# A change to a kernel

A Trainium2 kernel in raw Bass. Each change is traced through the code before it is run; then its result is given, and at the end why.

## The inputs

The reference program's inputs, by name, type and shape:

~~~text
x: float32 [8, 128, 512]
ctx_4096: float32 [8, 128, 512]
mask_BxSxS2_bk0: bool [8, 128, 128]
L0_attn_Wq: float32 [512, 512]
L0_attn_Wk: float32 [128, 512]
L0_attn_Wv: float32 [128, 512]
L0_attn_Wo: float32 [512, 512]
L0_xattn_position_bias: float32 [32, 128, 128]
L0_xattn_ln_weight: float32 [512]
L0_xattn_w_q: float32 [4096, 512]
L0_xattn_w_k: float32 [4096, 512]
L0_xattn_w_v: float32 [4096, 512]
L0_xattn_w_out: float32 [512, 4096]
L0_ffn_W_base: float32 [512, 512]
L0_ffn_b_base: float32 [512]
L0_ffn_lora_A: float32 [16, 8, 512]
L0_ffn_lora_B: float32 [16, 512, 8]
L0_ffn_router_W: float32 [16, 512]
L0_ffn_router_b: float32 [16]
L0_ffn_domain_prior: float32 [16]
L0_ffn_active: int32 [4]
~~~

## The kernel

This version passes the check below. Parts that the changes do not touch are left out, as marked.

~~~python
from contextlib import ExitStack
from dataclasses import dataclass
from typing import Any, Callable
import numpy as np
import concourse.bass as bass
from concourse import mybir
ALU = mybir.AluOpType
ACT = mybir.ActivationFunctionType
AX_X = mybir.AxisListType.X
F32 = mybir.dt.float32
F32R = mybir.dt.float32r
I32 = mybir.dt.int32
U8 = mybir.dt.uint8
P = 128
B, T, D = 8, 128, 512
KC = D // P
# ... lines 17 to 23 left out
HALF = B // 2
# ... lines 25 to 31 left out
PARTS = ((0, 0), (0, 1), (1, 0))
NE = E * RK + E
EXPERT_INPUTS = ("wbase", "war", "wB", "b_base")
def gate(nc, spare):
    nc.vector.memset(spare, 0.0)
class Chain:
    def __init__(self, eng, sem, start):
        self.eng, self.sem, self.start, self.n = eng, sem, start, 0
# ... lines 40 to 62 left out
class Memory:
    def __init__(self, nc, whole):
# ... lines 65 to 70 left out
        self.xnT = split(left, whole, "xnT", [P, KC, B * T])
        self.acc = left(whole, "acc", [P, B, D])
        self.stage = left(whole, "stage", [P, KC * B * T])
        self.ident = left(whole, "ident", [P, P])
        self.spare = left(whole, "spare", [P, 4])
# ... lines 76 to 90 left out
        self.stx, self.mvx, self.rstx = (left(whole, "st_x", [P, B, 6]), left(whole, "mv_x", [P, B, 2]),
                                         left(whole, "rstd_x", [P, B]))
        self.sty, self.mvy, self.rsty = (left(whole, "st_y", [P, B, 6]), left(whole, "mv_y", [P, B, 2]),
                                         left(whole, "rstd_y", [P, B]))
        self.nmry = left(whole, "minus_mean_rstd", [P, B])
        with ExitStack() as first:
# ... lines 97 to 99 left out
            self.wout = split(left, first, "wout1", [P, KC, D])
            self.onT = split(left, first, "onT", [P, KC, T])
            self.y, self.x1, self.xn = (left(first, n, [P, D]) for n in ("y1", "x1", "xn"))
            self.on = left(first, "on", [P, H1, DH1])
            self.lnw = left(first, "lnw", [P, D])
            self.causal = left(first, "causal", [P, T])
            self.v1 = left(first, "v1", [P, 4, G1, DH1 + 1])
            self.wq = split(right, first, "wq1", [P, KC, D])
# ... lines 108 to 110 left out
            self.rot_a, self.rot_b, self.rot = (right(first, n, [P, D + KV1]) for n in ("rot_a", "rot_b", "rot"))
# ... lines 112 to 119 left out
        left(whole, "rest_of_k3T1", [P, D])
        self.at = split(left, whole, "at", [P, 2, HG, HALF * T])
        self.wo = split(left, whole, "wo", [P, HG, D])
        self.o_raw = left(whole, "o_raw", [P, HG, D])
# ... lines 124 to 130 left out
        def sem(name):
            return whole.enter_context(nc.semaphore(name))
# ... lines 133 to 143 left out
def self_attention(nc, a, sem, banks, mem):
    acc, stage, ident, spare, xnT = mem.acc, mem.stage, mem.ident, mem.spare, mem.xnT
# ... lines 146 to 150 left out
    on, onT, y, x1, xn = mem.on, mem.onT, mem.y, mem.x1, mem.xn
    minus_half, eps, mx, nmx, rs, st, mv, cols = (mem.half1, mem.eps1, mem.mx1, mem.nmx1, mem.rs, mem.st, mem.mv,
                                                  mem.cols)
    wq_raw = stage[:, 0:KC * D].rearrange("p (c n) -> p c n", c=KC)
    wkv_raw = stage[:, KC * D:KC * (D + 2 * KV1)].rearrange("p (c n) -> p c n", c=KC)
    wout_raw = acc[:, 0:KC, :]
# ... lines 157 to 175 left out
    s_y, s_bn, s_mv, s_r, s_x1, s_acc = (sem("a_" + n) for n in ("y", "bn", "mean_var", "inverse_roots", "x1", "acc"))
# ... lines 177 to 203 left out
    def gpsimd(pool):
# ... lines 205 to 210 left out
        def xT_lo(b):
            pool.wait_ge(s_xhi, b + 1)
            at_least(pool, s_q, b - 1)
            nc.gpsimd.tensor_tensor(xT[1][:, b % 2], xT_raw[:], f32(xT[0][:, b % 2]), ALU.subtract).then_inc(s_xlo, 1)
        def inverse_roots(b):
            link = Chain(pool, c_pool, 4 * b)
            pool.wait_ge(s_mv, b + 1)
            link.link(nc.gpsimd.tensor_tensor(cols[:, 0:1], mv[:, 1:2], eps[:], ALU.add))
            link.link(nc.gpsimd.tensor_tensor(cols[:, 0:1], cols[:, 0:1], minus_half[:], ALU.pow))
            link.link(nc.gpsimd.tensor_tensor(cols[:, 1:2], cols[:, 0:1], cols[:, 0:1], ALU.mult))
            nc.gpsimd.tensor_tensor(cols[:, 1:2], cols[:, 1:2], mv[:, 1:2], ALU.mult).then_inc(c_pool, 1)
            assert link.n == 3
            pool.wait_ge(c_pool, 4 * b + 4)
            nc.gpsimd.tensor_tensor(cols[:, 2:3], cols[:, 1:2], eps[:], ALU.add).then_inc(s_r, 1)
# ... lines 225 to 230 left out
        def step(t, j):
            if j % 2 == 0 and live(t - 2):
                n = (t - 2) * G1 + j
                pool.wait_ge(s_mx, n + 1)
                nc.gpsimd.tensor_tensor(sm[:, j % 2], sm[:, j % 2],
                                        mx[:, j % 2].rearrange("p (r one) -> p r one", one=1)
                                        .broadcast_to([P, R1, T]), ALU.subtract).then_inc(s_sub, 1)
            if j == 0 and live(t - 4):
                inverse_roots(t - 4)
            if j == (3 if t == 1 else 5) and live(t):
# ... lines 241 to 243 left out
                nc.gpsimd.tensor_tensor(rot[:], rot_a[:], rot_b[:], ALU.add).then_inc(s_rot, 1)
            if j == 7 and live(t):
                pool.wait_ge(s_hi3, t + 1)
                nc.gpsimd.tensor_tensor(q3[:, :, 2 * DH1:3 * DH1],
                                        rot[:, 0:D].rearrange("p (h d) -> p h d", d=DH1),
                                        q3[:, :, 0:DH1], ALU.subtract).then_inc(s_q3lo, 1)
            if j == 3 and live(t - 4):
                b = t - 4
                pool.wait_ge(s_x1, b + 1)
                nc.gpsimd.tensor_tensor(acc[:, b], x1[:], x1[:], ALU.add).then_inc(s_acc, 1)
# ... lines 254 to 258 left out
            if j == 7 and t == 2:
                pool.wait_ge(s_wo1, KC)
                nc.gpsimd.dma_start(acc[:], a["x"]).then_inc(s_res, 16)
                nc.gpsimd.dma_start(stage[:], a["cT"]).then_inc(s_stage, 16)
        return step
    def scalar(act):
# ... lines 265 to 268 left out
        def stack_copy(b, m, nth):
# ... lines 270 to 274 left out
            g = slice(4 * (m - 4), 4 * (m - 4) + 4)
# ... lines 276 to 287 left out
        def step(t, j):
# ... lines 289 to 305 left out
            if j == (6 if late(t) else 2) and live(t - 4):
                b = t - 4
                act.wait_ge(s_xnT, b + 1)
                nc.scalar.copy(xnT[0][:, :, b * T:(b + 1) * T],
# ... lines 310 to 319 left out
            if j == 6 and live(t):
                act.wait_ge(s_rot, t + 1)
                at_least(act, s_t3, 6 * t)
                nc.scalar.copy(k3[:, :, 0, 0:DH1].bitcast(F32R),
                               rot[:, D:D + KV1].rearrange("p (g d) -> p g d", d=DH1)).then_inc(s_khi, 1)
                nc.scalar.copy(q3[:, :, 0:2 * DH1].bitcast(F32R).rearrange("p h (two d) -> p h two d", two=2),
                               rot[:, 0:D].rearrange("p (h one d) -> p h one d", one=1, d=DH1)
                               .broadcast_to([P, H1, 2, DH1])).then_inc(s_hi3, 1)
        return step
    def vector(dve):
        dve.wait_ge(s_whi, 1)
        nc.vector.tensor_tensor(wkv[1][:], wkv_raw, f32(wkv[0][:]), ALU.subtract).then_inc(s_wkv, 1)
        for i in range(2):
            dve.wait_ge(s_whi, 2 + i)
            nc.vector.tensor_tensor(wq[1][:, 2 * i:2 * i + 2], wq_raw[:, 2 * i:2 * i + 2],
                                    f32(wq[0][:, 2 * i:2 * i + 2]), ALU.subtract).then_inc(s_wq, 1)
        dve.wait_ge(s_rope, 16)
        dve.wait_ge(s_fill, 1)
        def turn(ps, lo, n, tab):
# ... lines 339 to 344 left out
            nc.vector.tensor_tensor(ra, src, table(0, 0, DH1), ALU.mult)
            nc.vector.tensor_tensor(rb[:, :, 0:half], src[:, :, half:DH1], table(1, 0, half), ALU.mult)
            return nc.vector.tensor_tensor(rb[:, :, half:DH1], src[:, :, 0:half], table(1, half, DH1), ALU.mult)
        def normalise(b, i):
            o = o_bank[i][:, 0:HB * (DH1 + 1)].rearrange("p (h d) -> p h d", d=DH1 + 1)
            hs = slice(i * HB, (i + 1) * HB)
# ... lines 351 to 353 left out
            nc.vector.tensor_tensor(on[:, hs, :], o[:, :, 0:DH1],
                                    rs[:, hs].rearrange("p (h one) -> p h one", one=1)
                                    .broadcast_to([P, HB, DH1]), ALU.mult).then_inc(s_on, 1)
        def step(t, j):
            if live(t - 2):
# ... lines 359 to 361 left out
                gate(nc, spare[:, j % 2:j % 2 + 1])
                for r in range(R1):
                    ins = nc.vector.tensor_tensor_reduce(
                        sm[:, j % 2, r], SA[:, r * T:(r + 1) * T], causal[:], 1.0, MASKED,
                        ALU.add, ALU.max, mx[:, j % 2, r:r + 1])
                ins.then_inc(s_mx, 1)
                if j % 2 == 1:
                    dve.wait_ge(s_mx, n + 1)
                    nc.vector.tensor_scalar(nmx[:], mx[:, 1], -1.0, None, ALU.mult).then_inc(s_neg, 1)
            if j == 1 and live(t):
                dve.wait_ge(s_kv, t + 1)
                at_least(dve, s_rot, t)
                turn(KVB, D, KV1, 2)
# ... lines 375 to 377 left out
            if j == (2 if late(t) else 1) and live(t - 4):
# ... lines 379 to 381 left out
                nc.vector.tensor_scalar(x1[:], y[:], mv[:, 0:1], cols[:, 0:1], ALU.subtract, ALU.mult)\
                    .then_inc(s_x1, 1)
                dve.wait_ge(s_x1, b + 1)
                nc.vector.scalar_tensor_tensor(out=xn[:], in0=x1[:], scalar=cols[:, 3:4], in1=lnw[:],
                                               op0=ALU.mult, op1=ALU.mult).then_inc(s_xn, 1)
            if j == 3 and live(t - 3):
                normalise(t - 3, 1)
            if j == (7 if late(t) else 3) and live(t - 4):
                b = t - 4
                dve.wait_ge(s_xnhi, b + 1)
                nc.vector.tensor_tensor(xnT[1][:, :, b * T:(b + 1) * T],
                                        KVB[:].rearrange("p (c t) -> p c t", c=KC),
                                        f32(xnT[0][:, :, b * T:(b + 1) * T]), ALU.subtract).then_inc(s_xnlo, 1)
            if j == 4 and live(t):
                dve.wait_ge(s_q, t + 1)
                turn(QB, 0, D, 0).then_inc(s_rq, 1)
# ... lines 398 to 404 left out
            if t == 2:
                for c in WOUT_PIECES.get(j, ()):
                    dve.wait_ge(s_wohi, 1)
                    nc.vector.tensor_tensor(wout[1][:, c], wout_raw[:, c], f32(wout[0][:, c]), ALU.subtract)\
                        .then_inc(s_wo1, 1)
            if j == 5 and live(t - 3):
                b = t - 3
                dve.wait_ge(s_onhi, b + 1)
                nc.vector.tensor_tensor(onT[1][:], KVB[:].rearrange("p (c t) -> p c t", c=KC), f32(onT[0][:]),
                                        ALU.subtract).then_inc(s_onlo, 1)
            if j == 6 and live(t):
                dve.wait_ge(s_khi, t + 1)
                nc.vector.tensor_copy(k3[:, :, 0, 2 * DH1:3 * DH1], k3[:, :, 0, 0:DH1])
                nc.vector.tensor_tensor(k3[:, :, 0, DH1:2 * DH1],
                                        rot[:, D:D + KV1].rearrange("p (g d) -> p g d", d=DH1),
                                        k3[:, :, 0, 0:DH1], ALU.subtract).then_inc(s_k3a, 1)
# ... lines 421 to 424 left out
            if j == 7 and live(t - 3):
# ... lines 426 to 428 left out
                nc.vector.tensor_tensor(y[:], QB[:], acc[:, b], ALU.add).then_inc(s_y, 1)
                dve.wait_ge(s_y, b + 1)
                nc.vector.bn_stats(st[:], y[:]).then_inc(s_bn, 1)
                dve.wait_ge(s_bn, b + 1)
                gate(nc, spare[:, 2:3])
                nc.vector.bn_aggr(mv[:], st[:]).then_inc(s_mv, 1)
        return step
    def tensor(pe, kT_taken):
        def four(bank, blocks):
            for k, blk in enumerate(blocks):
                ins = nc.tensor.transpose(bank[:, k * T:(k + 1) * T], blk, ident[:])
            return ins
        def x_times(b, out, w, lo, n):
            return product(nc, out, [[(xT[p][:, b % 2, c, :], w[q][:, c, lo:lo + n]) for c in range(KC)]
                                     for p, q in PARTS])
# ... lines 444 to 519 left out
        def step(t, j):
# ... lines 521 to 542 left out
            if j == (0 if t == 1 else 2) and 0 < t < B:
                at_least(pe, s_y, t - 3)
                at_least(pe, s_rq, t)
                x_times(t, QB[:, 0:D // 2], wq, 0, D // 2)
            if j == (0 if t == 1 else 3) and 0 < t < B:
                x_times(t, QB[:, D // 2:D], wq, D // 2, D // 2).then_inc(s_q, 1)
# ... lines 549 to 569 left out
            if j == 6 and live(t - 3):
# ... lines 571 to 576 left out
                product(nc, QB[:], [[(onT[p][:, c, :], wout[q][:, c, :]) for c in range(KC)]
                                    for p, q in PARTS]).then_inc(s_wout, 1)
# ... lines 579 to 581 left out
def product(nc, out, parts, start=True):
    pairs = [p for part in parts for p in part]
    for i, (lhs, rhs) in enumerate(pairs):
        ins = nc.tensor.matmul(out, lhs, rhs, start=start and i == 0, stop=i == len(pairs) - 1)
    return ins
def layer(nc, a, sem, banks, mem, prev_a, out_d):
    with ExitStack() as ctx:
        xnT, acc, stage, ident, spare = mem.xnT, mem.acc, mem.stage, mem.ident, mem.spare
        cT, mask8, mask, qk_raw, v_raw, o_raw = mem.cT, mem.mask8, mem.mask, mem.qk_raw, mem.v_raw, mem.o_raw
        wqk, wv, wo, bias, bm, qT, kT, v = mem.wqk, mem.wv, mem.wo, mem.bias, mem.bm, mem.qT, mem.kT, mem.v
        sm, pr, prT, at = mem.sm, mem.pr, mem.prT[:, 0], mem.at
        mx, nmx, sums, rsum = mem.mx, mem.nmx, mem.sums, mem.rsum
        small, active, active_f, hit, prior_eps = mem.small, mem.active, mem.active_f, mem.hit, mem.prior_eps
        router_b, prior, iota = (small[n] for n in ("router_b", "prior", "iota"))
        count, logit0, minus_half, eps = mem.count, mem.logit0, mem.half2, mem.eps2
        logit, nmax, alpha, asum = mem.logit, mem.nmax, mem.alpha, mem.asum
        stx, mvx, rstx, sty, mvy, rsty, nmry = mem.stx, mem.mvx, mem.rstx, mem.sty, mem.mvy, mem.rsty, mem.nmry
        QB, KVB, TA, SA, SB_, PT1, O0, O1 = banks
        S = [SB_, PT1]
        PQ, PK, PT, PO = TA, QB, O1, KVB
        PX = [O0, SA]
        LAST = B + 2
        at0, views = 0, {}
        for name in EXPERT_INPUTS:
            n0 = a[name].shape[1]
            views[name] = stage[:, at0:at0 + n0]
            at0 += n0
        wb_raw = views["wbase"].rearrange("p (c n) -> p c n", c=KC)
        war_raw = views["war"].rearrange("p (c n) -> p c n", c=KC)
        wB, b_base = views["wB"], views["b_base"]
        wb = [cT[i][:, :, 0:D] for i in range(2)]
        war = [cT[i][:, :, D:D + NE] for i in range(2)]
        x2 = qk_raw[0][:].rearrange("p q c j -> p (q c j)").rearrange("p (i d) -> p i d", i=2)
        upool = qk_raw[1][:].rearrange("p q c j -> p (q c j)")
        u = upool[:, 0:2 * P].rearrange("p (i e r) -> p i e r", i=2, r=RK)
        uT = upool[:, 2 * P:4 * P]
        y2 = v_raw[:].rearrange("p c j -> p (c j)").rearrange("p (i d) -> p i d", i=2)
        first_v_raw = qk_raw[1][:].rearrange("p q c j -> p (q c j)").rearrange("p (c j) -> p c j", c=KC)
        first_qk1_raw = qk_raw[0][:]
        PIECES = 4
        def piece(ap, k):
# ... lines 623 to 628 stand in the diff
        e_bnx, e_mvx, e_vex, e_rx = sem("c_bn_x"), sem("c_mean_var_x"), sem("c_var_eps_x"), sem("c_rstd_x")
        e_bny, e_mvy, e_vey, e_pwy, e_ry = (sem("c_" + n) for n in ("bn_y", "mean_var_y", "var_eps_y", "rstd_y", "shift_y"))
        e_x2, e_xb, e_xt, e_xh, e_xl = (sem("c_" + n) for n in ("x2", "x2_bias", "x2_transposed", "x2T_hi", "x2T_lo"))
# ... lines 632 to 637 stand in the diff
        s_mask = sem("b_mask")
        s_qk_in = [sem(f"b_qk{i}_in") for i in range(HG)]
        s_v_in, s_o_in, s_bias_in = sem("b_v_in"), sem("b_o_in"), sem("b_bias_in")
        s_wqk_h = [sem(f"b_wqk{i}_hi") for i in range(HG)]
        s_wqk = [sem(f"b_wqk{i}") for i in range(HG)]
        s_wv_h, s_wv = sem("b_wv_hi"), sem("b_wv")
        s_wo_h, s_wo = sem("b_wo_hi"), sem("b_wo")
        s_bm = sem("b_bias_mask")
        s_q, s_k, s_qT, s_kT = sem("b_q"), sem("b_k"), sem("b_qT"), sem("b_kT")
        s_v, s_vc = sem("b_v"), sem("b_v_copied")
        s_s, s_nm, s_e, s_p = sem("b_scores"), sem("b_negmax"), sem("b_exp"), sem("b_probs")
        s_t, s_prT, s_pv = sem("b_probs_transposed"), sem("b_prT"), sem("b_pv")
        s_ah, s_al = sem("b_at_hi"), sem("b_at_lo")
        s_out, s_acc = sem("b_out"), sem("b_acc")
        c_dve = sem("b_dve_chain")
        DVE_CHAIN = 3
        block = ctx.enter_context(nc.Block())
        def one(ap, g):
            return ap[bass.ds(g, 1)]
        def groups(eng, step):
            step(0, True, False)
            with eng.Fori(1, NG - 1) as g:
                step(g, False, False)
            step(NG - 1, False, True)
        def old_out(g, s, first):
            if first:
                return None
            return (B * (g - 1), B * (g - 1) + HALF, B * (g - 1) + HALF, B * g)[s]
        @block.sync
        def _(sp):
            def load_qk(i, g):
                sp.dma_start(qk_raw[i][:], one(a["wqk"], g)[:, :, i].rearrange("g p q c j -> p (g q) c j"))\
                    .then_inc(s_qk_in[i], 16)
            def load_v(g):
# ... lines 672 to 677 left out
            load_qk(0, 0)
            sp.dma_start(first_v_raw, one(a["wv"], 0).rearrange("g p c j -> p (g c) j")).then_inc(s_v_in, 16)
            for n0 in ("router_b", "prior", "iota"):
                sp.dma_start(small[n0][:], a[n0]).then_inc(e_small, 16)
            sp.dma_start(active[:], a["active"].partition_broadcast(P)).then_inc(e_act_in, 16)
            sp.wait_ge(s_wqk[0], 1)
            sp.dma_start(first_qk1_raw, one(a["wqk"], 0)[:, :, 1].rearrange("g p q c j -> p (g q) c j"))\
                .then_inc(s_qk_in[1], 16)
            sp.wait_ge(prev_a.s_s, B * G1)
            sp.dma_start(mask8[:], a["mask"]).then_inc(s_mask_in, 16)
            load_bias(0)
            sp.wait_ge(prev_a.s_xnT, B)
            load_o(0)
            sp.wait_ge(s_clo, PIECES)
            def next_group(g, between=None):
                sp.wait_ge(s_wv, g + 1)
                load_v(g + 1)
                sp.wait_ge(s_wqk[0], g + 1)
                load_qk(0, g + 1)
                sp.wait_ge(s_wqk[1], g + 1)
                load_qk(1, g + 1)
                if between is not None:
                    between()
                sp.wait_ge(s_wo, g + 1)
                load_o(g + 1)
                sp.wait_ge(s_bm, TILES * g + TILES)
                load_bias(g + 1)
            def load_experts():
                at = 0
                for name in EXPERT_INPUTS:
                    n = a[name].shape[1]
                    sp.dma_start(stage[:, at:at + n], a[name]).then_inc(s_experts_in, 16)
                    at += n
            next_group(0, load_experts)
# ... lines 712 to 718 stand in the diff
        def _(pool):
            def bias_mask(g, s, first):
                n = TILES * g + s
                if s == 0:
                    pool.wait_ge(s_bias_in, 16 * g + 16)
                if not first or s >= 2:
                    pool.wait_ge(s_nm, n - 1)
                nc.gpsimd.tensor_tensor(bm[:, s % 2], mask[:, HALF * (s // HG):HALF * (s // HG + 1), :],
                                        bias[:, s % HG:s % HG + 1, :].broadcast_to([P, HALF, T]), ALU.add)\
                    .then_inc(s_bm, 1)
            def rstd_x(p):
                pool.wait_ge(e_mvx, 2 * p + 2)
                nc.gpsimd.tensor_tensor(rstx[:, 2 * p:2 * p + 2], mvx[:, 2 * p:2 * p + 2, 1], eps[:], ALU.add)\
                    .then_inc(e_vex, 1)
                pool.wait_ge(e_vex, p + 1)
                nc.gpsimd.tensor_tensor(rstx[:, 2 * p:2 * p + 2], rstx[:, 2 * p:2 * p + 2], minus_half[:], ALU.pow)\
                    .then_inc(e_rx, 1)
            def add_bias(b):
                pool.wait_ge(e_x2, b + 1)
                nc.gpsimd.tensor_tensor(acc[:, b], x2[:, b % 2], b_base, ALU.add).then_inc(e_xb, 1)
            def rstd_y(b):
                pool.wait_ge(e_mvy, b + 1)
                nc.gpsimd.tensor_tensor(rsty[:, b:b + 1], mvy[:, b, 1:2], eps[:, 0:1], ALU.add).then_inc(e_vey, 1)
                pool.wait_ge(e_vey, b + 1)
                nc.gpsimd.tensor_tensor(rsty[:, b:b + 1], rsty[:, b:b + 1], minus_half[:, 0:1], ALU.pow)\
                    .then_inc(e_pwy, 1)
                pool.wait_ge(e_pwy, b + 1)
                nc.gpsimd.tensor_scalar(nmry[:, b:b + 1], mvy[:, b, 0:1], rsty[:, b:b + 1], -1.0, ALU.mult, ALU.mult)\
                    .then_inc(e_ry, 1)
            nc.gpsimd.memset(eps[:], LN_EPS)
            nc.gpsimd.memset(minus_half[:], -0.5).then_inc(e_half, 1)
            pool.wait_ge(e_half, 1)
            step_a = prev_a.gpsimd(pool)
            def hi_c(k):
# ... lines 753 to 803 left out
        def _(act):
# ... lines 805 to 846 left out
            def hi_x2(b):
                act.wait_ge(e_xt, b + 1)
                nc.scalar.copy(xnT[0][:, :, b * T:(b + 1) * T], XT[b % 2][:].rearrange("p (c t) -> p c t", c=KC))\
# ... lines 850 to 853 left out
            def copy_uT(p):
                act.wait_ge(e_ut, p + 1)
                nc.scalar.copy(uT, UT[:, 0:2 * T]).then_inc(e_uc, 1)
            def last_norm(b):
                act.wait_ge(e_ry, b + 1)
                nc.scalar.activation(acc[:, b], y2[:, b % 2], ACT.Identity, bias=nmry[:, b:b + 1],
                                     scale=rsty[:, b:b + 1]).then_inc(e_o, 1)
            def step(g, first, last):
                for s in range(TILES):
# ... lines 863 to 890 left out
                    if s == 1 and last:
                        act.wait_ge(s_experts_in, 16 * len(EXPERT_INPUTS))
                        act.wait_ge(s_k, TILES * NG - 2)
                        for c in range(KC):
                            nc.scalar.copy(wb[0][:, c], wb_raw[:, c]).then_inc(e_wbh, 1)
# ... lines 896 to 907 left out
                            nc.scalar.activation(hit[:, 0:1], mem.half1[:], ACT.Exp).then_inc(e_lp, 1)
                        copy_k(n + 1, s + 1)
                    if not (last and s == TILES - 1):
                        copy_prT(n - 1, False)
                    b = (HALF + 2 * s) % B
                    c = 2 * n + HALF
                    has_v = not (last and s in (1, 3))
                    used = (None if first else TILES * g) if s < 2 else TILES * g + 2
                    if last and s == 2:
                        b, c, used = B - 2, B * NG - 2, TILES * g
                    if has_v:
                        copy_v(c, b, used)
                    at_hi(n - 1, (s - 1) % TILES, old_out(g, s, first))
                    if has_v:
                        copy_v(c + 1, b + 1, used)
                if last:
                    n = TILES * NG
                    copy_prT(n - 1, False)
                    at_hi(n - 1, TILES - 1, B * (NG - 1))
                    for b in range(4):
                        hi_x2(b)
                    exp_alpha(0)
                    exp_alpha(1)
                    copy_uT(0)
                    hi_x2(4)
                    hi_x2(5)
                    copy_uT(1)
                    exp_alpha(2)
                    hi_x2(6)
                    hi_x2(7)
                    last_norm(0)
                    last_norm(1)
                    exp_alpha(3)
                    copy_uT(2)
# ... lines 942 to 948 stand in the diff
                nc.scalar.copy(v[:, b:b + 2, :].rearrange("p b n -> p (b n)"), PQ[:]).then_inc(s_vc, 2)
            step_a = prev_a.scalar(act)
            for t in range(LAST):
                for j in range(G1):
                    step_a(t, j)
                    if t == LAST - 1 and j == 2:
                        copy_q(0, 0)
                    if t == LAST - 1 and j == 4:
                        copy_k(0, 0)
                    if t == LAST - 1 and j == 6:
                        copy_two_v(0)
            step_a(LAST, 0)
            step_a(LAST, 1)
            copy_two_v(2)
            step_a(LAST, 2)
            groups(act, step)
        @block.vector
        def _(dve):
            def lo(parts, raw, s_h, s_done, count):
                dve.wait_ge(s_h, count)
                nc.vector.tensor_tensor(parts[1][:], raw[:], f32(parts[0][:]), ALU.subtract).then_inc(s_done, 1)
            def masked_scores(n, s, first, link):
                dve.wait_ge(s_s, n + 1)
                dve.wait_ge(s_bm, n + 1)
                if not first or s >= 2:
                    dve.wait_ge(s_e, n - 1)
                gate(nc, spare[:, s % 2:s % 2 + 1])
                for k in range(HALF):
                    ins = nc.vector.tensor_tensor_reduce(sm[:, s % 2, k], S[s % 2][:, k * T:(k + 1) * T],
                                                         bm[:, s % 2, k], 1.0, FLOOR, ALU.add, ALU.max,
                                                         mx[:, s % 2, k:k + 1])
                link.link(ins)
                nc.vector.tensor_scalar(nmx[:, s % 2], mx[:, s % 2], -1.0, None, ALU.mult).then_inc(s_nm, 1)
            def normalise(n, s, link):
# ... lines 983 to 985 left out
                nc.vector.tensor_tensor(pr[:, s % 2], pr[:, s % 2],
                                        rsum[:, s % 2].rearrange("p (b one) -> p b one", one=1)
                                        .broadcast_to([P, HALF, T]), ALU.mult).then_inc(s_p, 1)
            def at_lo(n, s):
                dve.wait_ge(s_ah, n + 1)
                nc.vector.tensor_tensor(at[1][:, s // HG, s % HG], PO[:], f32(at[0][:, s // HG, s % HG]),
                                        ALU.subtract).then_inc(s_al, 1)
            def accumulate(n, j, b):
                dve.wait_ge(s_out, 2 * n - HALF + j + 1)
                dve.wait_ge(s_acc, 2 * n - HALF)
                nc.vector.tensor_tensor(acc[:, b], acc[:, b], PX[b % 2][:], ALU.add).then_inc(s_acc, 1)
            def stats_x(b):
                dve.wait_ge(s_acc, B * (NG - 1) + b + 1)
                nc.vector.bn_stats(stx[:, b], acc[:, b]).then_inc(e_bnx, 1)
                dve.wait_ge(e_bnx, b + 1)
                gate(nc, spare[:, 2:3])
                nc.vector.bn_aggr(mvx[:, b], stx[:, b]).then_inc(e_mvx, 1)
            def norm_x(b):
                dve.wait_ge(e_rx, b // 2 + 1)
                if b >= 2:
                    dve.wait_ge(e_xt, b - 1)
                    dve.wait_ge(e_xb, b - 1)
                nc.vector.tensor_scalar(x2[:, b % 2], acc[:, b], mvx[:, b, 0:1], rstx[:, b:b + 1], ALU.subtract,
                                        ALU.mult).then_inc(e_x2, 1)
            def lo_x2(b):
                tok = slice(b * T, (b + 1) * T)
                dve.wait_ge(e_xh, b + 1)
                nc.vector.tensor_tensor(xnT[1][:, :, tok], XT[b % 2][:].rearrange("p (c t) -> p c t", c=KC),
                                        f32(xnT[0][:, :, tok]), ALU.subtract).then_inc(e_xl, 1)
# ... lines 1015 to 1018 left out
            def soft(p):
# ... lines 1020 to 1022 left out
                link.link(nc.vector.tensor_tensor(logit[:], ar[:, :, E * RK:NE], wide(logit0[:], E), ALU.add))
                link.link(nc.vector.tensor_reduce(nmax[:], logit[:], AX_X, ALU.max))
                nc.vector.tensor_tensor(logit[:], logit[:], tall(nmax[:]), ALU.subtract).then_inc(e_lg, 1)
                dve.wait_ge(e_e, p + 1)
                link.link(nc.vector.tensor_tensor(alpha[:], alpha[:], wide(count[:], E), ALU.mult))
                link.link(nc.vector.reduce_sum(asum[:], alpha[:], AX_X))
                link.link(nc.vector.reciprocal(asum[:], asum[:]))
                link.link(nc.vector.scalar_tensor_tensor(out=alpha[:], in0=alpha[:], scalar=SCALING,
                                                         in1=tall(asum[:]), op0=ALU.mult, op1=ALU.mult))
# ... lines 1032 to 1034 left out
                nc.vector.tensor_tensor(u, ar[:, :, 0:E * RK].rearrange("p i (e r) -> p i e r", r=RK),
                                        alpha[:].rearrange("p i (e one) -> p i e one", one=1)
                                        .broadcast_to([P, 2, E, RK]), ALU.mult).then_inc(e_u, 1)
            def sum_y(b):
                dve.wait_ge(e_base, b + 1)
                dve.wait_ge(e_xb, b + 1)
                if b >= 2:
                    dve.wait_ge(e_o, b - 1)
                nc.vector.tensor_tensor(y2[:, b % 2], BASE[b % 3][:], acc[:, b], ALU.add).then_inc(e_y, 1)
                dve.wait_ge(e_y, b + 1)
                nc.vector.bn_stats(sty[:, b], y2[:, b % 2]).then_inc(e_bny, 1)
                dve.wait_ge(e_bny, b + 1)
                gate(nc, spare[:, 3:4])
                nc.vector.bn_aggr(mvy[:, b], sty[:, b]).then_inc(e_mvy, 1)
            def experts_constants():
# ... lines 1050 to 1054 left out
                for k in range(1, EA):
                    pre.link(nc.vector.tensor_scalar(hit[:], iota[:], active_f[:, k:k + 1], None, ALU.is_equal))
                    pre.link(nc.vector.tensor_tensor(count[:], count[:], hit[:], ALU.add))
                pre.link(nc.vector.tensor_tensor(logit0[:], logit0[:], router_b[:], ALU.add))
                pre.link(nc.vector.tensor_scalar(hit[:], count[:], 0.0, MASKED, ALU.is_equal, ALU.mult))
                pre.link(nc.vector.tensor_tensor(logit0[:], logit0[:], hit[:], ALU.add))
            def step(g, first, last):
                for s in range(TILES):
# ... lines 1063 to 1081 left out
                    if s == 3 and last:
                        dve.wait_ge(e_warh, 1)
                        nc.vector.tensor_tensor(war[1], war_raw, f32(war[0]), ALU.subtract).then_inc(e_war, 1)
# ... lines 1085 to 1088 left out
                    if s == 1 and last:
                        for c in range(KC):
                            dve.wait_ge(e_wbh, c + 1)
                            nc.vector.tensor_tensor(wb[1][:, c], wb_raw[:, c], f32(wb[0][:, c]), ALU.subtract)\
# ... lines 1093 to 1101 left out
                    if first and s == 2:
                        dve.wait_ge(e_small, 48)
                        nc.vector.tensor_scalar(prior_eps[:], prior[:], PRIOR_EPS, None, ALU.add).then_inc(e_pe, 1)
                    if first and s == TILES - 1:
                        experts_constants()
                if last:
                    n = TILES * NG
                    at_lo(n - 1, TILES - 1)
                    norm_x(0)
                    norm_x(1)
                    stats_x(2)
                    lo_x2(0)
                    lo_x2(1)
                    stats_x(3)
                    accumulate(n, 0, 4)
                    norm_x(2)
                    norm_x(3)
                    accumulate(n, 1, 5)
                    stats_x(4)
                    stats_x(5)
                    soft(0)
                    accumulate(n, 2, 6)
                    lo_x2(2)
                    lo_x2(3)
                    accumulate(n, 3, 7)
                    norm_x(4)
                    norm_x(5)
                    soft(1)
                    stats_x(6)
                    stats_x(7)
                    lo_x2(4)
                    lo_x2(5)
                    norm_x(6)
                    norm_x(7)
                    sum_y(0)
                    sum_y(1)
                    soft(2)
                    lo_x2(6)
                    lo_x2(7)
# ... lines 1141 to 1148 stand in the diff
                    .then_inc(s_clo, 1)
            def first_lo(parts, raw, s_h, s_done):
                dve.wait_ge(s_h, 1)
                nc.vector.tensor_tensor(parts[1][:], raw, f32(parts[0][:]), ALU.subtract).then_inc(s_done, 1)
            step_a = prev_a.vector(dve)
            for t in range(LAST):
                for j in range(G1):
                    step_a(t, j)
                    if t == LAST - 2 and j == 3:
                        first_lo(wqk[0], qk_raw[0][:], s_wqk_h[0], s_wqk[0])
                    if t == LAST - 2 and j in (5, 7):
                        lo_c((j - 5) // 2)
                    if t == LAST - 1 and j == 0:
                        first_lo(wv, first_v_raw, s_wv_h, s_wv)
                    if t == LAST - 1 and j in (2, 3):
                        lo_c(j)
                    if t == LAST - 1 and j == 5:
                        first_lo(wqk[1], first_qk1_raw, s_wqk_h[1], s_wqk[1])
            step_a(LAST, 1)
            step_a(LAST, 3)
            dve.wait_ge(s_mask_in, 16)
            nc.vector.tensor_scalar(mask[:], mask8[:], -1.0, -MASKED, ALU.add, ALU.mult).then_inc(s_mask, 1)
            groups(dve, step)
        @block.tensor
        def _(pe):
            def project_q(g, m):
                i, half = m % HG, m // HG
                tok = slice(half * HALF * T, (half + 1) * HALF * T)
                pe.wait_ge(s_wqk[i], g + 1)
                product(nc, PQ[:], [[(wqk[i][p][:, 0, c], xnT[q][:, c, tok]) for c in range(KC)] for p, q in PARTS])\
                    .then_inc(s_q, 1)
            def project_k(g, m, bank=PK):
                i, half = m % HG, m // HG
                pe.wait_ge(s_wqk[i], g + 1)
                tok = slice(half * HALF * T, (half + 1) * HALF * T)
                product(nc, bank[:], [[(wqk[i][p][:, 1, c], cT[q][:, c, tok]) for c in range(KC)] for p, q in PARTS])\
                    .then_inc(s_k, 1)
            def project_v(b):
                product(nc, PX[b % 2][:, 0:HG * DH2],
                        [[(cT[p][:, c, b * T:(b + 1) * T], wv[q][:, c, :]) for c in range(KC)] for p, q in PARTS])\
                    .then_inc(s_v, 1)
            def first_project(w, part):
                other, out = ((xnT, PQ), (cT, PK))[w]
                pairs = [(wqk[0][p][:, w, c], other[q][:, c, 0:HALF * T]) for p, q in PARTS for c in range(KC)]
                half = len(pairs) // 2
                for i in range(part * half, (part + 1) * half):
                    ins = nc.tensor.matmul(out[:], *pairs[i], start=i == 0, stop=i == len(pairs) - 1)
                if part == 1:
                    ins.then_inc((s_q, s_k)[w], 1)
            def first_project_v(b):
                product(nc, PQ[:, (b % 2) * HG * DH2:(b % 2 + 1) * HG * DH2],
                        [[(cT[p][:, c, b * T:(b + 1) * T], wv[q][:, c, :]) for c in range(KC)] for p, q in PARTS])\
# ... lines 1201 to 1228 left out
            def scores(n, s, first):
# ... lines 1230 to 1233 left out
                for k in range(HALF):
                    tok = slice(k * T, (k + 1) * T)
# ... lines 1236 to 1253 left out
            def output(b, half, fresh=None):
                tok = slice((b - half * HALF) * T, (b - half * HALF + 1) * T)
                for i in range(HG):
                    for p, q in PARTS:
                        if fresh is not None and i == HG - 1 and (p, q) == PARTS[0]:
# ... lines 1259 to 1261 left out
                        ins = nc.tensor.matmul(PX[b % 2][:], at[p][:, half, i, tok], wo[q][:, i, :],
                                               start=i == 0 and (p, q) == PARTS[0],
                                               stop=i == HG - 1 and (p, q) == PARTS[-1])
                ins.then_inc(s_out, 1)
            def transpose_x2(b):
# ... lines 1267 to 1269 left out
                else:
                    pe.wait_ge(e_xl, b - 1)
                for c in range(KC):
                    ins = nc.tensor.transpose(XT[b % 2][:, c * T:(c + 1) * T], x2[:, b % 2, c * P:(c + 1) * P], ident[:])
                ins.then_inc(e_xt, 1)
            def x2_times(out, b, w, stop):
                pairs = [(xnT[p][:, c, b * T:(b + 1) * T], w[q][:, c, :]) for p, q in PARTS for c in range(KC)]
                for i, (lhs, rhs) in enumerate(pairs):
                    ins = nc.tensor.matmul(out, lhs, rhs, start=i == 0, stop=stop and i == len(pairs) - 1)
                return ins
            def experts_a(p):
                if p == 0:
                    pe.wait_ge(e_war, 1)
                if p < 2:
                    pe.wait_ge(s_nm, TILES * NG - 1 + p)
                else:
                    pe.wait_ge(e_u, p - 1)
                for i in range(2):
                    pe.wait_ge(e_xl, 2 * p + i + 1)
                    ins = x2_times(AR[p % 2][:, i * NE:(i + 1) * NE], 2 * p + i, war, True)
                ins.then_inc(e_ar, 1)
            def base(b):
                if b == 0:
                    pe.wait_ge(e_wb, KC)
                    pe.wait_ge(s_al, TILES * NG)
                elif b < 3:
                    pe.wait_ge(s_acc, B * NG - 2 + b)
                else:
                    pe.wait_ge(e_y, b - 2)
                pe.wait_ge(e_xl, b + 1)
                x2_times(BASE[b % 3][:], b, wb, False)
            def transpose_u(p):
                pe.wait_ge(e_u, p + 1)
                if p == 0:
                    pe.wait_ge(s_prT, TILES * NG)
                else:
                    pe.wait_ge(e_uc, p)
                for i in range(2):
                    ins = nc.tensor.transpose(UT[:, i * T:(i + 1) * T], u[:, i].rearrange("p e r -> p (e r)"), ident[:])
                ins.then_inc(e_ut, 1)
            def experts_b(b):
# ... lines 1311 to 1316 stand in the diff
                    if first and s < 2:
                        first_tiles(s)
                        continue
                    sp = (s - 1) % TILES
                    had_out = not (first and s < 3)
                    scores(n, s, first)
                    if not (last and s == TILES - 1):
                        project_q(g if s < TILES - 1 else g + 1, (s + 1) % TILES)
                        project_k(g if s < TILES - 1 else g + 1, (s + 1) % TILES)
                    transposes(n - 1, sp)
                    v_ready = B * g if s == 0 else B * g + HALF * (sp // HG + 1)
                    def out(j):
                        if j == 0 and s == 2:
                            pe.wait_ge(s_wo, g + 1)
                        output((HALF + 2 * s + j) % B, 0 if s >= 2 else 1, n if j == 0 and s in (0, 2) else None)
                    if last and s in (1, 3):
                        for j in range(2):
                            pe.wait_ge(s_acc, 2 * n - 5 + j)
                            out(j)
                            if j == 0:
                                pv(n - 1, sp, v_ready, False)
                        continue
                    moved = last and s == 2
                    for j in range(2):
                        b = B - 2 + j if moved else (HALF + 2 * s + j) % B
                        pe.wait_ge(s_wv, g + 1 if s < 2 or moved else g + 2)
                        if had_out:
                            pe.wait_ge(s_acc, 2 * n - 5 + j)
                        pe.wait_ge(s_vc, 2 * n + (1 if moved else 3) + j)
                        project_v(b)
                        if j == 0:
                            pv(n - 1, sp, v_ready, False)
                    for j in range(2):
                        pe.wait_ge(s_vc, 2 * n + HALF + j + (-1 if moved else 1))
                        out(j)
                if last:
                    n = TILES * NG
                    transposes(n - 1, TILES - 1)
                    pv(n - 1, TILES - 1, B * NG, False)
                    for j in range(HALF):
                        pe.wait_ge(s_acc, 2 * n - 5 + j)
                        output(HALF + j, 1, n if j == 0 else None)
                        if j == 0:
                            transpose_x2(0)
                            transpose_x2(1)
                        if j == 1:
                            experts_a(0)
                            transpose_x2(2)
                            transpose_x2(3)
                    experts_a(1)
                    base(0)
                    transpose_u(0)
                    transpose_x2(4)
                    transpose_x2(5)
                    base(1)
                    experts_b(0)
                    experts_b(1)
                    transpose_u(1)
                    experts_a(2)
                    base(2)
                    transpose_x2(6)
                    transpose_x2(7)
                    base(3)
                    experts_b(2)
                    experts_b(3)
                    experts_a(3)
                    base(4)
                    transpose_u(2)
                    base(5)
                    experts_b(4)
                    experts_b(5)
# ... lines 1388 to 1395 stand in the diff
                    step_a(t, j)
                    if t < LAST - 1:
                        continue
                    if j == 0:
                        pe.wait_ge(prev_a.s_xnlo, HALF)
                        pe.wait_ge(prev_a.s_q3T, 4 * B)
                        pe.wait_ge(s_wqk[0], 1)
                    if j == 2:
                        pe.wait_ge(prev_a.s_y, B - 2)
                        pe.wait_ge(s_clo, PIECES // 2)
                    if j < 4:
                        first_project(j // 2, j % 2)
                    if j == 4:
                        pe.wait_ge(s_qT, 1)
                        pe.wait_ge(s_wv, 1)
                    if j in (4, 5):
                        first_project_v(j - 4)
                    if j == 7:
                        pe.wait_ge(s_vc, 2)
                        first_project_v(2)
            step_a(LAST, 0)
            first_project_v(3)
            step_a(LAST, 1)
            step_a(LAST, 2)
            groups(pe, step)
def rope_tables():
    f = np.float32
    inv = (1.0 / np.power(f(500000.0), np.arange(0, DH1, 2, dtype=f) / f(DH1))).astype(f)
    wavelen = (f(2.0 * np.pi) / inv).astype(f)
    lo, hi = 1024 / 4.0, 1024 / 1.0
    inv2 = np.where(wavelen > hi, inv / f(32.0), inv).astype(f)
    smooth = ((f(1024) / wavelen - f(1.0)) / f(3.0)).astype(f)
    smoothed = ((f(1.0) - smooth) * inv2 / f(32.0) + smooth * inv2).astype(f)
    medium = ~(wavelen < hi) & ~(wavelen > lo)
# ... lines 1430 to 1436 left out
def kernel(x, ctx_4096, mask_BxSxS2_bk0, L0_attn_Wq, L0_attn_Wk, L0_attn_Wv, L0_attn_Wo, L0_xattn_position_bias,
# ... lines 1438 to 1455 left out
    arrays = {
# ... lines 1457 to 1464 left out
        "wo": wo2.T.reshape(NG, HG, DH2, D).transpose(0, 2, 1, 3),
# ... lines 1466 to 1469 left out
        "war": chunks(np.concatenate([arr(L0_ffn_lora_A).reshape(E * RK, D), arr(L0_ffn_router_W)], axis=0).T)
        .reshape(P, -1),
        "wB": arr(L0_ffn_lora_B).transpose(0, 2, 1).reshape(E * RK, D),
# ... lines 1473 to 1486 left out
    aps["out"] = nc.dram_tensor("out_0", (B, T, D), F32, kind="ExternalOutput").ap()
# ... lines 1488 to 1490 left out
~~~

## The check

Each version is built for the chip and then run in the instruction-level simulator with its race detector on. The run must end, and the outputs must be finite and agree with the reference within bounds. A version can fail by a data race, a semaphore race, a deadlock, NaN or inf, wrong values, a read of memory that it has not written, or a refusal by the build. The simulator fills memory that was never written with NaN and refuses most reads of bytes that still belong to an earlier tile.

## Change 1, to the kernel above

~~~diff
--- before.py
+++ after.py
@@ -623,6 +623,8 @@
             return ap[:, 2 * (k % 2):2 * (k % 2) + 2, k // 2 * HALF * T:(k // 2 + 1) * HALF * T]
         cT_raw = stage[:].rearrange("p (c n) -> p c n", c=KC)
         XT, AR, UT, BASE = [PQ, PK], S, PT, [PO, PX[0], PX[1]]
+        HALVES = [slice(0, D // 2), slice(D // 2, D)]
+        LAST_BASE = [BASE[(B - 1) % 3][:, 0:D // 2], XT[0][:, 0:D // 2]]
         e_small, e_act_in, e_half = sem("c_small_in"), sem("c_active_in"), sem("c_minus_half")
         e_pe, e_lp, c_pre = sem("c_prior_eps"), sem("c_log_prior"), sem("c_pre_chain")
         e_wbh, e_wb, e_warh, e_war = sem("c_wb_hi"), sem("c_wb"), sem("c_war_hi"), sem("c_war")
@@ -632,6 +634,7 @@
         e_ar, e_lg, e_e, c_soft, e_u, e_ut, e_uc = (sem("c_" + n) for n in (
             "experts_a", "logits", "alpha_exp", "soft_chain", "u", "u_transposed", "uT"))
         e_base, e_y, e_o, e_st = sem("c_sum"), sem("c_y"), sem("c_o"), sem("c_stored")
+        e_last = sem("c_last_o")
         SOFT = 6
         s_mask_in, s_experts_in = sem("b_mask_in"), sem("b_experts_in")
         s_chi, s_clo = sem("b_ctx_hi"), sem("b_ctx_lo")
@@ -712,7 +715,10 @@
             with sp.Fori(1, NG - 1) as g:
                 next_group(g)
             for b in range(B):
-                sp.wait_ge(e_o, b + 1)
+                if b < B - 1:
+                    sp.wait_ge(e_o, b + 1)
+                else:
+                    sp.wait_ge(e_last, 1)
                 sp.dma_start(out_d[b * T:(b + 1) * T, :], acc[:, b]).then_inc(e_st, 16)
             sp.wait_ge(e_st, 16 * B)
         @block.gpsimd
@@ -942,7 +948,7 @@
                     last_norm(2)
                     last_norm(3)
                     copy_uT(3)
-                    for b in range(4, B):
+                    for b in range(4, B - 1):
                         last_norm(b)
             def copy_two_v(b):
                 act.wait_ge(s_v, b + 2)
@@ -1141,8 +1147,25 @@
                     sum_y(2)
                     sum_y(3)
                     soft(3)
-                    for b in range(4, B):
+                    for b in range(4, B - 1):
                         sum_y(b)
+                    last_sum()
+            def last_sum():
+                b = B - 1
+                dve.wait_ge(e_xb, B)
+                dve.wait_ge(e_o, b - 1)
+                for h in range(2):
+                    dve.wait_ge(e_base, b + 1 + h)
+                    nc.vector.tensor_tensor(y2[:, b % 2, HALVES[h]], LAST_BASE[h], acc[:, b, HALVES[h]], ALU.add)\
+                        .then_inc(e_y, 1)
+                    dve.wait_ge(e_y, b + 1 + h)
+                    nc.vector.bn_stats(stx[:, h], y2[:, b % 2, HALVES[h]]).then_inc(e_bny, 1)
+                dve.wait_ge(e_bny, b + 2)
+                gate(nc, spare[:, 3:4])
+                nc.vector.bn_aggr(mvy[:, b], stx[:, 0:2].rearrange("p h s -> p (h s)")).then_inc(e_mvy, 1)
+                dve.wait_ge(e_pwy, B)
+                nc.vector.tensor_scalar(acc[:, b], y2[:, b % 2], mvy[:, b, 0:1], rsty[:, b:b + 1], ALU.subtract,
+                                        ALU.mult).then_inc(e_last, 1)
             def lo_c(k):
                 dve.wait_ge(s_chi, k + 1)
                 nc.vector.tensor_tensor(piece(cT[1], k), piece(cT_raw, k), f32(piece(cT[0], k)), ALU.subtract)\
@@ -1311,6 +1334,16 @@
                 pe.wait_ge(e_uc, b // 2 + 1)
                 nc.tensor.matmul(BASE[b % 3][:], uT[:, (b % 2) * T:(b % 2 + 1) * T], wB, start=False, stop=True)\
                     .then_inc(e_base, 1)
+            def last_base(h):
+                if h == 0:
+                    pe.wait_ge(e_y, B - 3)
+                    pe.wait_ge(e_xl, B)
+                    pe.wait_ge(e_uc, B // 2)
+                pairs = [(xnT[p][:, c, (B - 1) * T:B * T], wb[q][:, c, HALVES[h]]) for p, q in PARTS for c in range(KC)]
+                for i, (lhs, rhs) in enumerate(pairs):
+                    nc.tensor.matmul(LAST_BASE[h], lhs, rhs, start=i == 0, stop=False)
+                nc.tensor.matmul(LAST_BASE[h], uT[:, ((B - 1) % 2) * T:((B - 1) % 2 + 1) * T], wB[:, HALVES[h]],
+                                 start=False, stop=True).then_inc(e_base, 1)
             def step(g, first, last):
                 for s in range(TILES):
                     n = TILES * g + s
@@ -1388,8 +1421,8 @@
                     transpose_u(3)
                     base(6)
                     experts_b(6)
-                    base(7)
-                    experts_b(7)
+                    for h in range(2):
+                        last_base(h)
             step_a = prev_a.tensor(pe, s_kT)
             for t in range(LAST):
                 for j in range(G1):
~~~

### Trace

**Step 1. The diff, hunk by hunk.**
- Names: `HALVES` gives columns 0:256 and 256:512. `LAST_BASE` gives columns 0:256 of `BASE[7 % 3]` and of `XT[0]`.
- New semaphore `e_last`.
- Sync: the store of `acc[:, 7]` waits for `e_last >= 1` instead of `e_o >= 8`.
- Scalar: `last_norm` runs for 4..6 only.
- Vector: `sum_y` runs for 4..6, then `last_sum()` writes `y2[:, 1]`, `stx[:, 0:2]`, `mvy[:, 7]` and `acc[:, 7]`, and increments `e_y`, `e_bny`, `e_mvy` and `e_last`.
- Tensor: `last_base(0)` and `last_base(1)` replace `base(7)` and `experts_b(7)`, with one `e_base` increment each.

**Step 2. Banks.** `BASE = [PO, PX[0], PX[1]]` is KVB, O0, SA, and 7 % 3 = 1 gives O0. `XT[0]` is `PQ`, bank TA. Both are used elsewhere at 512 columns, so the 256-column slices fit. The two outputs lie in different banks, so Vector may read O0 while TensorE writes TA. The Trainium skill's PSUM page makes simultaneous access to one bank and quadrant an error; the split avoids that between the halves.

**Step 3. Is O0 free when `last_base(0)` starts?** Its previous tenant is b = 4. Its reader is `sum_y(4)`, whose add raises `e_y` to 5. `pe.wait_ge(e_y, B - 3)` waits for exactly 5, the same value `base(7)` used as `b - 2`. O0 is free.

**Step 4. Is TA free when `last_base(1)` starts?** TA last receives `transpose_x2(6)`. It is read by Scalar in `hi_x2(6)` and by Vector in `lo_x2(6)`. `lo_x2` waits on `e_xh`, then increments `e_xl`. The wait `e_xl >= 8` covers `lo_x2(6)` and `lo_x2(7)`, hence both Scalar reads as well. That wait sits under `h == 0`, ahead of both halves on the same engine. No printed code uses TA afterwards. The suspected bank clash does not exist.

**Step 5. Accumulation and operands.** In each half there are 3 parts times 4 chunks = 12 matmuls, with `start` on the first only, then the `uT` by `wB` matmul with `start=False, stop=True`. O0 and TA each hold one open group. A first matmul clears written bits for its whole bank, but nothing live remains in either bank. `wb[q][:, c, HALVES[h]]` is 128 by 256 and `wB[:, HALVES[h]]` matches it in width. The token slice is 7·128:8·128. `uT` uses columns 128:256, which is what `b % 2 = 1` selected before. `e_uc >= 4` matches `b // 2 + 1` for b = 7. `e_wb` was already waited for at `base(0)`. The sums cover the same products as before.

**Step 6. Counts on `e_base`.** `experts_b(0..6)` gives 7, and the halves give 8 and 9. `last_sum` waits for 8 and 9. `sum_y(b)` waits for at most 7. All increments come from TensorE, and the TensorE page says matmuls complete in program order, so each threshold has a single meaning.

**Step 7. `y2[:, 1]` reuse.** Its previous tenant is b = 5, read by `last_norm(5)`. `dve.wait_ge(e_o, b - 1)` is `e_o >= 6`, meaning norms 0..5. Scalar reaches `last_norm(5)` once `e_ry >= 6`, which depends on `sum_y(5)`, already issued, so no cycle arises. The earlier `bn_stats` read of b = 5 was waited for through `e_bny`. `acc[:, 7]` with the base bias is covered by `e_xb >= 8`.

**Step 8. Vector read-after-write.** The Vector page warns that the `DRAIN` after every Vector op does not make same-engine reads safe. Adds raise `e_y` to 8 and 9, with a wait for 8 before the first `bn_stats` and 9 before the second. The statistics raise `e_bny` from 7 to 8 and 9, and the wait is `b + 2 = 9` before `bn_aggr`. The `e_y >= 9` wait also covers the whole-row read in the final `tensor_scalar`. Every dependency carries a wait.

**Step 9. Could `stx[:, 0:2]` still have a reader?** Those rows held token groups 0 and 1, read by `bn_aggr(mvx[:, b], stx[:, b])`. `norm_x(0)` waits for `e_rx >= 1`, and Pool raised that only after `e_mvx >= 2`. Those reads finished long before. `stx` is `[P, B, 6]` in `whole`, so the rearranged pair is a contiguous `[P, 12]`. It holds two six-value records with equal counts of 256, so `bn_aggr` yields the mean and variance of the 512 columns. The Trainium skill does not say how `bn_aggr` treats several records; combining them is what an aggregation of statistics is for.

**Step 10. Scale on Pool.** `bn_aggr` raises `e_mvy` to 8. `rstd_y(7)` adds epsilon and takes the power, raising `e_pwy` to 8. Its call site is left out, but the old `last_norm(7)` waited for `e_ry >= 8`, so the passing code had to make the call. Vector waits for `e_pwy >= 8`, which also orders the `mvy[:, 7]` read behind its write. Pool's following `nmry` operation only reads `rsty` and `mvy`, as Vector does, and nobody overwrites them. Its `e_ry` increment to 8 is left without a waiter, which is harmless.

**Step 11. Final write.** `(y2 - mean) * rstd` equals the former scale-and-shift Identity. It overwrites `acc[:, 7]`, whose reads by the two adds ended before `e_y = 9`. The scalars are `[P, 1]` at fp32, which suits `tensor_scalar`. `e_last` goes to 1 and Sync then stores.

**Step 12. Sync and totals.** For b = 0..6 Sync needs `e_o` up to 7, and `last_norm(0..6)` gives 7. Eight stores bring `e_st` to 128, matching `16 * B`. One more semaphore is added; the full list of names is partly left out. `last_sum` is defined after `step` but before `groups` calls it.

**Step 13. Forecast.** No fault was found. The riskiest new access is the write to TA by `last_base(1)`, closed by `pe.wait_ge(e_xl, B)`. Next is the two-record `bn_aggr`, closed by `dve.wait_ge(e_bny, b + 2)`. The version is expected to pass.

Verdict before the run: it passes the check (chance of passing: 90 in 100).

### Result

The version passed the check. It also gave the right result on a Trainium2 chip.

## Why change 1 passed

A near version failed with a semaphore race:

~~~text
SemaphoreRace: DVE (I-3160) increments semaphore 190:c_o from 7 to 8 and is not ordered after SP (I-155)'s wait for it >= 7, which can be met by Activation (I-1638) (incremented it to 7) and also by this update: on hardware the wait may pass after either.
~~~

From that version to this one:

~~~diff
--- before.py
+++ after.py
@@ -635,4 +635,5 @@
             "experts_a", "logits", "alpha_exp", "soft_chain", "u", "u_transposed", "uT"))
         e_base, e_y, e_o, e_st = sem("c_sum"), sem("c_y"), sem("c_o"), sem("c_stored")
+        e_last = sem("c_last_o")
         SOFT = 6
         s_mask_in, s_experts_in = sem("b_mask_in"), sem("b_experts_in")
@@ -715,5 +716,8 @@
                 next_group(g)
             for b in range(B):
-                sp.wait_ge(e_o, b + 1)
+                if b < B - 1:
+                    sp.wait_ge(e_o, b + 1)
+                else:
+                    sp.wait_ge(e_last, 1)
                 sp.dma_start(out_d[b * T:(b + 1) * T, :], acc[:, b]).then_inc(e_st, 16)
             sp.wait_ge(e_st, 16 * B)
@@ -1162,5 +1166,5 @@
                 dve.wait_ge(e_pwy, B)
                 nc.vector.tensor_scalar(acc[:, b], y2[:, b % 2], mvy[:, b, 0:1], rsty[:, b:b + 1], ALU.subtract,
-                                        ALU.mult).then_inc(e_o, 1)
+                                        ALU.mult).then_inc(e_last, 1)
             def lo_c(k):
                 dve.wait_ge(s_chi, k + 1)
~~~

The easiest place to break is the hand-over of output row 7 from Scalar to Vector. `last_norm` now runs for 0..6 and takes `e_o` to 7; Vector alone writes the final `acc[:, 7]` and signals `e_last`. Sync waits on `e_o` for rows 0..6 and on `sp.wait_ge(e_last, 1)` for row 7, so each semaphore has one incrementing engine and each threshold one meaning.

The near version kept `.then_inc(e_o, 1)` on that Vector instruction. `last_sum` waits only for `dve.wait_ge(e_o, b - 1)`, which is 6. Nothing orders `last_norm(6)` before Vector's final write, so either can be the increment that brings `e_o` to 7. The message names this: DVE (I-3160) raises `c_o` and is not ordered after SP (I-155)'s wait for 7, which Activation (I-1638) can also meet. If Vector's came first, Sync could store `acc[:, 6]` before Scalar normalised it; that bad store is not run. The three places that differ declare `e_last` and move Vector's signal and Sync's last wait to it.

The rule, from the message: an increment that a wait does not count, but by which it can also be met, must be ordered after that wait or after the increments that the wait counts. Separately, TA's reuse is held by `pe.wait_ge(e_xl, B)`, and the statistics by `dve.wait_ge(e_bny, b + 2)`.

The trace in hindsight. The forecast was right. Step 12 came closest to deciding it: Sync needs `e_o` up to 7, `last_norm(0..6)` gives 7; step 11 adds that `e_last` goes to 1. The trace counted totals but never asked why Vector may not signal `e_o`, though step 7 had the deciding number, `e_o >= 6`. Recounted against the code: 12 matmuls and one more per half, `e_base` 9, `e_y` 9, `e_bny` 9, `e_mvy` 8, `e_st` 128. Step 10 inferred the call of `rstd_y(7)` from left-out lines; the run's end agrees with it. Step 9 guessed that `bn_aggr` combines two records; the right result in simulator and on chip supports that.

To carry over. When the last trip of a loop moves to another engine, check whether its completion signal still feeds a semaphore that the old engine also increments, and whether that increment is ordered after the old engine's last one or after the waits on lower values. If it is not, matching totals do not make the waits safe.
